# A change to a kernel

A Trainium2 kernel in raw Bass. Each change is traced through the code before it is run; then its result is given, and at the end why.

## The inputs

From the reference program:

~~~python
kernel_name = 'mk_xattn_ffn_d4_seqx_r8_94c0ba'
~~~

The reference program's inputs, by name, type and shape:

~~~text
x: float32 [32, 64, 128]
ctx_1024: float32 [32, 64, 128]
L0_xattn_ln1_g: float32 [128]
L0_xattn_ln1_b: float32 [128]
L0_xattn_ln2_g: float32 [128]
L0_xattn_ln2_b: float32 [128]
L0_xattn_Wq: float32 [128, 1024]
L0_xattn_Wkv: float32 [128, 2048]
L0_xattn_Wo: float32 [1024, 128]
L0_ffn_ln_gamma: float32 [128]
L0_ffn_ln_beta: float32 [128]
L0_ffn_fc1_q: int32 [128, 512]
L0_ffn_fc1_scales: float32 [1, 512]
L0_ffn_fc1_bias: float32 [512]
L0_ffn_fc2_q: int32 [512, 128]
L0_ffn_fc2_scales: float32 [4, 128]
L0_ffn_fc2_bias: float32 [128]
L1_xattn_Wq: float32 [128, 128]
L1_xattn_bq: float32 [128]
L1_xattn_Wk: float32 [128, 128]
L1_xattn_bk: float32 [128]
L1_xattn_Wv: float32 [128, 128]
L1_xattn_bv: float32 [128]
L1_xattn_Wo: float32 [128, 128]
L1_xattn_bo: float32 [128]
L1_ffn_w_r1: float32 [128, 32]
L1_ffn_b_r1: float32 [32]
L1_ffn_w_r2: float32 [32, 8]
L1_ffn_b_r2: float32 [8]
L1_ffn_w_h1: float32 [128, 32]
L1_ffn_b_h1: float32 [32]
L1_ffn_w_h2: float32 [32, 1]
L1_ffn_b_h2: float32 [1]
L1_ffn_expert_w1: float32 [8, 256, 64]
L1_ffn_expert_b1: float32 [8, 64]
L1_ffn_expert_w2: float32 [8, 64, 384]
L1_ffn_expert_b2: float32 [8, 384]
L1_ffn_w_s1: float32 [256, 64]
L1_ffn_b_s1: float32 [64]
L1_ffn_w_s2: float32 [64, 384]
L1_ffn_b_s2: float32 [384]
L1_ffn_shared_weight: float32 []
L1_ffn_w_f1: float32 [128, 256]
L1_ffn_b_f1: float32 [256]
L1_ffn_w_f2: float32 [256, 128]
L1_ffn_b_f2: float32 [128]
L1_ffn_integration_weight: float32 [128]
L1_ffn_mu: float32 [128]
L2_xattn_Wq: float32 [128, 128]
L2_xattn_bq: float32 [128]
L2_xattn_Wk: float32 [128, 128]
L2_xattn_bk: float32 [128]
L2_xattn_Wv: float32 [128, 128]
L2_xattn_bv: float32 [128]
L2_xattn_Wo: float32 [128, 128]
L2_xattn_bo: float32 [128]
L2_ffn_W_in: float32 [128, 512]
L2_ffn_b_in: float32 [512]
L2_ffn_W_out: float32 [512, 128]
L2_ffn_b_out: float32 [128]
L3_xattn_Wq: float32 [128, 128]
L3_xattn_bq: float32 [128]
L3_xattn_Wk: float32 [128, 128]
L3_xattn_bk: float32 [128]
L3_xattn_Wv: float32 [128, 128]
L3_xattn_bv: float32 [128]
L3_xattn_Wo: float32 [128, 128]
L3_xattn_bo: float32 [128]
L3_ffn_gate_w: float32 [8, 128]
L3_ffn_weight: float32 [8, 128, 128]
~~~

## The kernel

This version passes the check below. Parts that the changes do not touch are left out, as marked.

~~~python
from contextlib import ExitStack
import numpy as np
import concourse.bass as bass
from concourse import mybir
F32 = mybir.dt.float32
BF16 = mybir.dt.bfloat16
I32 = mybir.dt.int32
U32 = mybir.dt.uint32
ALU = mybir.AluOpType
ACT = mybir.ActivationFunctionType
AX = mybir.AxisListType
B, S, D = 32, 64, 128
P = 128
TILES = B * S // P
# ... lines 15 to 23 left out
E, HE = 8, 64
# ... lines 25 to 27 left out
class At:
    def __init__(self, n, pair=None):
        self.n, self.pair = n, pair
    def __sub__(self, k):
        return At(self.n - k, self.pair)
    def times(self, a, b=0):
        v = a * self.n + b
        return v if self.pair is None else self.pair * (2 * a) + v
    def valid(self, tiles):
        return 0 <= self.n < tiles
class Banks:
    def __init__(self):
        self.count = [0] * BANKS
    def plan(self, order, tiles, last):
# ... lines 42 to 48 left out
        fills.per_pair = [sum((b[0] == k) + (b[1] == k) for b in fills.banks.values()) for k in range(BANKS)]
# ... lines 50 to 58 left out
    def bank(self, job, t):
        b = self.banks[job]
        return b[t.n] if isinstance(b, dict) else b[t.n % 2]
    def before(self, job, t, more=0):
# ... lines 63 to 92 left out
CONST, NCONST = pack([("ident", P), ("two", HE), ("head", H2), ("half", 2), ("iota", E), ("m1", P),
                      ("m2", S), ("m3", S), ("sel", EC * P), ("selw", 2 * P)])
def build(nc, A, out, stop=99):
    banks = Banks()
    ctx = ExitStack()
    with ctx:
# ... lines 99 to 105 left out
        x_tok = sb("x_tok", [P, TILES * D])
        lnT = sb("lnT", [P, B * S])
        cT = sb("cT", [P, B * S])
        ctx_tok = sb("ctx_tok", [P, TILES * D])
# ... lines 110 to 175 left out
        psum = ctx.enter_context(nc.psum_tensor("psum", [P, BANKS, 512], F32))
        def ps(k, n=512, m=0):
            return psum[:, k, m:m + n]
# ... lines 179 to 182 left out
        def keep_clock(pe, k, n):
            for _ in range(n):
                nc.tensor.matmul(ps(k, P), ident, ident, start=True, stop=True)
        def filled(eng, plan, job, t):
            eng.wait_ge(full[plan.bank(job, t)], plan.before(job, t, 1))
        def stored(eng, plan, job, t):
            eng.wait_ge(free[plan.bank(job, t)], plan.before(job, t, 2))
# ... lines 190 to 297 left out
        def act_setup(act):
            act.preload_act_table(ACT.Exp)
            for c in range(4):
                filled(act, setup_plan, f"A{c}", T0)
                nc.scalar.activation(sclA[:, 8 * (c // 2) + c % 2:8 * (c // 2) + 8:2, :], ps(c).rearrange("p (h d) -> p h d", h=4), ACT.Copy, scale=1.0 / 8.0).then_inc(free[c], 1)
        def act_setup_rest(act):
            nc.scalar.activation(dv("tanh"), vec("shared"), ACT.Tanh, scale=0.5).then_inc(sw_tanh, 1)
            for n, scale in enumerate((D ** -0.5, DH2 ** -0.5, DH2 ** -0.5)):
                nc.scalar.activation(bqs[:, n:n + 1], vec(f"a{n + 1}_bq"), ACT.Copy, scale=scale).then_inc(bqs_ready, 1)
# ... lines 307 to 364 left out
        class Norm:
# ... lines 366 to 369 left out
            def take(self):
                self.tiles += TILES
                return self.tiles - TILES
# ... lines 373 to 408 left out
        def xt(t):
            return cols(x_tok, t)
        class Tail:
# ... lines 412 to 421 left out
            def add(self, dve, t, job="out", scale=None, stats=True):
# ... lines 423 to 427 left out
                if scale is None:
                    nc.vector.tensor_tensor(xt(t), xt(t), ps(k, P), ALU.add).then_inc(free[k], 1)
                else:
                    nc.vector.scalar_tensor_tensor(out=xt(t), in0=ps(k, P), scalar=scale, in1=xt(t),
# ... lines 432 to 434 left out
            def stats(self, dve, t, job="out"):
                stored(dve, self.plan, job, t)
                self.norm.stats(dve, xt(t), t, self.base)
            def moments(self, dve, t, job="out"):
                stored(dve, self.plan, job, t)
                self.norm.moments(dve, xt(t), t)
# ... lines 441 to 450 left out
            def apply(self, dve, t):
                if not self.double:
                    self.turned(dve, t)
                self.norm.apply(dve, xt(t), t, self.base)
            def add_bias(self, pool, t):
# ... lines 456 to 458 left out
                for k, b in enumerate(self.bias):
# ... lines 460 to 463 left out
                    pool.tensor_tensor(xt(t), xt(t), b, ALU.add).then_inc(self.bias_added, 1)
# ... lines 465 to 478 left out
            def store(self, act, t):
                k = self.plan.bank(self.job, t)
                filled(act, self.plan, self.job, t)
                if self.affine:
                    m = nc.scalar.activation(cols(lnT, t), ps(k, P), ACT.Identity, bias=vec(self.affine + "_b"),
                                             scale=vec(self.affine + "_g"))
                else:
                    m = nc.scalar.activation(cols(lnT, t), ps(k, P), ACT.Copy)
# ... lines 487 to 509 left out
        FULL_STEPS = TILES + 4
        LATE = TILES - C1 // P
# ... lines 512 to 514 left out
        def front_step(order, step):
            return [(kind, step - lag) for kind, lag in order if 0 <= step - lag < TILES]
        def front_jobs(step):
            jobs = [(a0, job, n, FRONT_BANKS[job]) for kind, n in front_step(FRONT_PE, step) for job in FRONT_OUT.get(kind, (kind,))]
# ... lines 519 to 547 left out
        v1, e1, p1, pT1, y1, qk1 = (list(x) for x in zip(*(
# ... lines 549 to 575 left out
        def turn_probs(pe, t, b):
            for half in range(2):
                job = f"t{b}{'ab'[half]}"
                fill(pe, a0, job, t)
                pe.wait_ge(a0_probs, t.times(4, 2 * b + half + 1))
                for j in range(4):
                    m = nc.tensor.transpose(ps(a0.bank(job, t), P, j * P), p0[:, b, 4 * half + j, :], ident)
                m.then_inc(full[a0.bank(job, t)], 1)
        def weigh_keys(pe, t, b):
            for half in range(2):
                job = f"u{b}{'ab'[half]}"
                fill(pe, a0, job, t)
                stored(pe, a0, f"t{b}{'ab'[half]}", t)
                nc.tensor.matmul(ps(a0.bank(job, t)), kvk[:, t.n % 2, b, :], pT0[:, b, 4 * half:4 * half + 4, :],
                                 start=True, stop=True).then_inc(full[a0.bank(job, t)], 1)
        FRONT_CLOCK = {('lat', 0): 2, ('queries', 0): 4, ('turn0', 0): 4, ('pt', 12): 5, ('l1', 13): 6}
        def front_clock(pe, kind, job, t):
            keep_clock(pe, a0.bank(job, t), FRONT_CLOCK.get((kind, t.n), 0))
        def front_pe(pe, kind, n_tile):
# ... lines 595 to 613 left out
            if kind == "score":
                u = t.n % 2
                for b in range(2):
                    for half in range(2):
                        job = f"s{b}{'ab'[half]}"
                        fill(pe, a0, job, t)
                        if b == 0 and half == 0:
                            for c in range(4):
                                stored(pe, a0, f"q{c}", t)
                        for j in range(4):
                            h = 8 * half + 2 * j
# ... lines 625 to 660 left out
            if kind == "pt":
# ... lines 662 to 665 left out
                nc.tensor.transpose(ps(k, P), p1[u], ident).then_inc(full[k], 1)
# ... lines 667 to 713 left out
        def exps(act, t, b):
            for half in range(2):
                filled(act, a0, f"s{b}{'ab'[half]}", t)
            act.wait_ge(a0_max, t.times(2, b + 1))
            for half in range(2):
                k = a0.bank(f"s{b}{'ab'[half]}", t)
                for j in range(4):
                    g = 4 * half + j
# ... lines 722 to 724 left out
        def front_act(act, kind, n_tile):
            t = At(n_tile)
            if kind == "h":
# ... lines 728 to 734 left out
                for c in range(FC):
                    nc.scalar.activation(hT0[:, c, :], ps(k, P, c * P), ACT.Tanh, bias=hb1[:, c:c + 1], scale=0.5)
                    m = nc.scalar.activation(z0[:, c, :], ps(k, P, c * P), ACT.Identity, bias=vec("f0_b1", c))
                m.then_inc(free[k], 1)
            if kind == "qk":
# ... lines 740 to 743 left out
                nc.scalar.activation(qk1[u][:, 0:P], ps(k, P), ACT.Identity, bias=bqs[:, 0:1], scale=D ** -0.5)
# ... lines 745 to 755 left out
            if kind == "pt":
                u, k = a1_slot(t), a0.bank("pt", t)
                filled(act, a0, "pt", t)
                nc.scalar.activation(pT1[u], ps(k, P), ACT.Copy).then_inc(free[k], 1)
            if kind == "turn0":
                k = a0.bank("t0a", t)
                filled(act, a0, "t0a", t)
                nc.scalar.activation(pT0[:, 0, 0:4, :], ps(k), ACT.Copy).then_inc(free[k], 1)
            if kind == "key":
                k = a0.bank("key", t)
                filled(act, a0, "key", t)
                nc.scalar.activation(kvk[:, t.n % 2, :, :], ps(k, 2 * P), ACT.Copy).then_inc(free[k], 1)
            if kind == "lat":
# ... lines 769 to 772 left out
                nc.scalar.activation(kvT[:, u, :, 0:S], ps(k, P).rearrange("p (b k) -> p b k", b=2), ACT.Identity,
                                     bias=vec("ln1_b"), scale=vec("ln1_g"))
                nc.scalar.activation(kvT[:, u, :, S:P], ps(k, P, P).rearrange("p (b k) -> p b k", b=2), ACT.Identity,
                                     bias=vec("ln2_b"), scale=vec("ln2_g")).then_inc(free[k], 1)
            if kind == "lnt":
                tail_a0.store(act, t)
            if kind == "u0":
                for half in range(2):
                    k = a0.bank(f"u0{'ab'[half]}", t)
                    filled(act, a0, f"u0{'ab'[half]}", t)
                    nc.scalar.activation(u0T[:, t.n % 2, 8 * half:8 * half + 8, 0 * S:1 * S],
                                         ps(k).rearrange("p (h q) -> p h q", h=8), ACT.Copy).then_inc(free[k], 1)
            if kind == "l1":
                tail_f0.store(act, t)
            if kind == "turn1":
                k = a0.bank("t1a", t)
                filled(act, a0, "t1a", t)
                nc.scalar.activation(pT0[:, 1, 0:4, :], ps(k), ACT.Copy).then_inc(free[k], 1)
            if kind == "l2":
                tail_a1.store(act, t)
            if kind == "u1":
                for half in range(2):
                    k = a0.bank(f"u1{'ab'[half]}", t)
                    filled(act, a0, f"u1{'ab'[half]}", t)
                    nc.scalar.activation(u0T[:, t.n % 2, 8 * half:8 * half + 8, 1 * S:2 * S],
                                         ps(k).rearrange("p (h q) -> p h q", h=8), ACT.Copy).then_inc(free[k], 1)
        def products_act(act):
            for c in range(4):
                filled(act, a0, f"B{c}", T0)
                nc.scalar.activation(prjB[:, 8 * (c // 2) + c % 2:8 * (c // 2) + 8:2, :], ps(4 + c).rearrange("p (h d) -> p h d", h=4), ACT.Copy) \
# ... lines 803 to 823 left out
        def front_dve(dve, kind, n_tile):
# ... lines 825 to 842 left out
            if kind == "own":
# ... lines 844 to 847 left out
                norm0.stats(dve, xt(t), t, 0)
# ... lines 849 to 861 left out
            if kind == "p":
# ... lines 863 to 866 left out
                nc.vector.tensor_scalar(p1[u], e1[u], sm1[:, u, 2:3], None, ALU.mult).then_inc(a1_probs, 1)
# ... lines 868 to 874 left out
            if kind == "apply":
                norm0.apply(dve, xt(t), t, 0)
# ... lines 877 to 898 left out
        def probs(pool, t, b):
            pool.wait_ge(a0_rsum, t.times(2, b + 1))
            for half in range(2):
                g = slice(4 * half, 4 * half + 4)
# ... lines 903 to 978 left out
        N1 = B * S // C1
# ... lines 980 to 1045 left out
        LAST, PREV = N1 - 1, N1 - 2
        def of_last(kind, arg=None):
# ... lines 1048 to 1083 left out
        def att_steps(order, done=()):
            return [x for step in range(TILES + ATT_LAST) for x in ((kind, step - lag) for kind, lag in order)
                    if 0 <= x[1] < TILES and x not in done]
        def att_plain(order):
            return att_steps([(kind, lag) for kind, lag in order if kind not in ("lnt0", "own", "apply", "root")])
        def att_outputs(kind):
            return {"s": ["s0", "s1", "s2", "s3"], "t": ["t1", "t0"]}.get(kind, [kind])
# ... lines 1091 to 1106 left out
        def of_first(kind, arg=None):
# ... lines 1108 to 1140 left out
        def with_late(order, new, engine):
            n = LATE_TILES.get(new)
# ... lines 1143 to 1156 left out
            order = put(order, new, [x for x in at if x[2] < TILES])
            if engine == "act" and n < TILES:
# ... lines 1159 to 1175 left out
        for i, x in enumerate(pe_order + a2_pe):
            if x[0] == "front":
                jobs = [(a0, job, x[2]) for job in FRONT_OUT.get(x[1], (x[1],))]
            else:
                jobs = [(f1, job, x[1]) for job in (outputs(x) if len(x) == 4 else att_outputs(x[0]))]
            for fills, job, n in jobs:
                k = END_BANKS.get((job, n), ATT_BANKS.get(job)) if i >= turning else len(small_jobs) % BANKS
# ... lines 1183 to 1210 left out
        f1_gap, f1_tanh, f1_onehot, f1_clamped, f1_log, f1_v, f1_xnext, f1_x = (
# ... lines 1212 to 1231 left out
        def f1_pe(pe, x):
# ... lines 1233 to 1235 left out
            def start(job):
                fill(pe, f1, job, t)
                if job == CLOCK_JOBS.get(kind):
                    keep_clock(pe, f1.bank(job, t), F1_CLOCK.get(x, 0))
# ... lines 1240 to 1319 left out
        def f1_act(act, x):
# ... lines 1321 to 1328 left out
            if kind == "K":
                act.wait_ge(f1_gap[n], nth(c, 1, 1))
                nc.scalar.activation(f1_th[:, n, :], f1_d[:, n, 1, :], ACT.Tanh).then_inc(f1_tanh[n], 1)
            if kind == "O":
                k = take("oh")
                nc.scalar.activation(f1_ohT[:, n, :], psum[0:96, k, :].bitcast(BF16)[:, 0:C1], ACT.Copy).then_inc(free[k], 1)
            if kind == "M":
# ... lines 1336 to 1338 left out
                nc.scalar.activation(f1_mask[n][MASKS.index(arg)], ps(k), ACT.Copy).then_inc(free[k], 1)
                stored(act, f1, f"m{it}{arg}", t)
                act.sem_inc(f1_kept, 1)
            if kind == "W":
                for s, job in enumerate(("cwA", "cwB")):
                    k = take(job)
                    nc.scalar.activation(f1_cw[:, n, 1 + s, :], ps(k), ACT.Identity, scale=dv("omsw")).then_inc(free[k], 1)
# ... lines 1346 to 1349 left out
            if kind == "C":
                jobs = [("A", arg), ("B", arg)] + [("s", p) for p in shared_parts(it, arg)]
                for s, p in jobs:
# ... lines 1353 to 1356 left out
                    else:
                        o = f1_tg[:, n, i, :] if p == GATE else f1_ta[n][:, i, :]
                        bias = (dv("hbg") if p == GATE else dv("hba")) if s == "s" else 0.0
                        m = nc.scalar.activation(o, ps(k), ACT.Tanh, bias=bias, scale=0.5)
# ... lines 1361 to 1376 left out
            if kind == "ha":
# ... lines 1378 to 1380 left out
                nc.scalar.activation(f1_lb[:, n, 0, :], ps(k), ACT.Tanh, bias=dv("hbh2"), scale=0.5).then_inc(free[k], 1)
        def f1_dve(dve, x, chain):
# ... lines 1383 to 1386 left out
            def link(m):
                chain[0] += 1
                m.then_inc(f1_chain, 1)
                dve.wait_ge(f1_chain, chain[0])
            if kind == "L":
# ... lines 1392 to 1410 left out
                nc.vector.scalar_tensor_tensor(out=f1_d[:, n, 1, :], in0=f1_d[:, n, 1, :], scalar=-0.5, in1=f1_d[:, n, 0, :],
                                               op0=ALU.add, op1=ALU.mult).then_inc(f1_gap[n], 1)
# ... lines 1413 to 1548 left out
        def f1_over(eng):
            for c in range(N1 - 2, N1):
# ... lines 1551 to 1584 left out
        def keep_keys(act, c, pieces=range(4)):
# ... lines 1586 to 1590 left out
            for h in pieces:
                m = nc.scalar.activation(km3[c][:, :, :, h, :], ps(k).rearrange("p (i b k) -> p i b k", i=TC, b=2), ACT.Identity,
                                         bias=bk3[:, h:h + 1], scale=head4[:, h:h + 1])
                if h == QUAD - 1:
                    m.then_inc(free[k], 1)
        def keep_values(act, c):
# ... lines 1597 to 1599 left out
            nc.scalar.activation(v3[:, c * C1:(c + 1) * C1], ps(k), ACT.Copy).then_inc(free[k], 1)
        def kept(eng, what, t):
            stored(eng, *ahead[what, t.n // TC])
        def attention(n, before, bias, own=None):
# ... lines 1604 to 1620 left out
            def on_pe(pe, kind, n_tile):
                t = At(n_tile)
                if (kind, n, n_tile) in ATT_CLOCK:
                    fill(pe, a, kind, t)
                    keep_clock(pe, a.bank(kind, t), ATT_CLOCK[kind, n, n_tile])
# ... lines 1626 to 1702 left out
            def on_act(act, kind, n_tile):
# ... lines 1704 to 1710 left out
                if kind == "v":
# ... lines 1712 to 1722 left out
                    for r in range(2):
                        rows_ = slice(r * S, (r + 1) * S)
                        m = nc.scalar.activation(Vx[rows_, u, :, r * 9:r * 9 + DH2], x[rows_, :].rearrange("p (g c) -> p g c", c=DH2), ACT.Copy)
                    m.then_inc(done, 1)
                if kind == "ot":
                    k = a.bank("ot", t)
                    filled(act, a, "ot", t)
                    nc.scalar.activation(oT2, ps(k, P), ACT.Copy).then_inc(free[k], 1)
                if kind == "t":
                    u = t.n % 2
                    for i in (1, 0):
                        k = a.bank(f"t{i}", t)
                        filled(act, a, f"t{i}", t)
                        nc.scalar.activation(pT2[:, u, 4 * i:4 * i + 4, :], ps(k), ACT.Copy).then_inc(free[k], 1)
                if kind == "qk":
# ... lines 1738 to 1743 left out
                    nc.scalar.activation(qT2[:, u, :], ps(k, P), ACT.Identity, bias=bqs[:, n - 1:n], scale=DH2 ** -0.5).then_inc(free[k], 1)
# ... lines 1745 to 1750 left out
            def on_dve(dve, kind, n_tile):
                t = At(n_tile)
                if kind == "own":
                    if t.n % TC == 0:
                        stored(dve, f1, "xo", At(t.n // TC))
                    before.norm.stats(dve, xt(t), t, before.base)
# ... lines 1757 to 1820 left out
            def dve_build(dve):
# ... lines 1822 to 1828 left out
                nc.vector.tensor_copy(Vx.rearrange("p u g (r c) -> p (u g) r c", c=9)[:, :, :, DH2],
                                      mat(const, CONST, "half").unsqueeze(1).to_broadcast((P, 4 * HALF, 2))).then_inc(a_built, 2)
# ... lines 1831 to 1869 left out
        LATE_OUT = {"s": ("s0", "s1", "s2", "s3"), "t": ("t1", "t0"), "f3 p": ("p0", "p1")}
        f2, a3, f3 = Fills(), Fills(), Fills()
        LATE_BANKS = {"s0": 0, "s1": 1, "s2": 2, "s3": 3, "ot": 4, "t1": 7, "t0": 6, "qk": 6, "out": 4, "f2 out": 5, "f2 turn": 7, "lnt": 7, "av": 4, "p0": 7, "p1": 6, "f3 gate": 5}
        LATE_JOBS = {"f2 out": "out", "f2 turn": "lnt", "f3 gate": "gate"}
        G3 = ((0, 4), (4, 8), (8, 12), (12, 15), (15, TILES))
        GATE_AT = (12, 17, 21, 23, 25)
        P_AT = (13, 14, 17, 18, 19, 20, 21, 21, 23, 23, 24, 25, 28, 31, 32, 33)
        LATE_PE = [("f3 gate", 0), ("s", 5), ("qk", 4), ("ot", 7), ("t", 6), ("out", 7), ("f3 p", 0), ("f2 out", 2), ("f2 turn", 3), ("av", 6),
                   ("lnt", 8)]
        LATE_ACT = [("qk", 4), ("ot", 7), ("t", 6), ("v", 5), ("f3 p", 0), ("f2 round", 0), ("f2 store", 3), ("s", 5), ("f3 exp", 0), ("lnt", 8)]
        LATE_DVE = [("f3 top", 0), ("max", 5), ("f2 apply", 3), ("tail", 8), ("add", 7), ("s", 5), ("stats a", 7), ("f3 p", 0), ("f2 add", 2),
                    ("rsum", 6), ("stats b", 7), ("f2 stats a", 2), ("av", 6), ("f2 stats b", 2), ("f2 whole", 0), ("f3 weights", 0)]
        LATE_POOL = [("f2 bias", 3), ("f3 pair", 0), ("tail", 7), ("f2 root", 2), ("f3 sum", 0)]
        LATE_STEPS = max(P_AT) + 1
        def late_order(order):
            out = []
            for step in range(LATE_STEPS):
                for kind, lag in order:
                    if kind in ("f3 p", "f3 pair", "f3 sum"):
                        out += [(kind, n) for n in range(TILES) if P_AT[n] == step]
                    elif kind[:3] == "f3 ":
                        out += [(kind, g) for g in range(len(G3)) if GATE_AT[g] == step]
                    elif 0 <= step - lag < TILES:
                        out += [(kind, step - lag)]
            return out
        def plan_late(order):
            jobs, turn = [], 0
            end = order.index(("s", TILES - 1)) + 3
            for i, (kind, n) in enumerate(order):
                fills = f2 if kind[:3] == "f2 " else f3 if kind[:3] == "f3 " else a3
                for job in LATE_OUT.get(kind, (kind,)):
                    k = LATE_BANKS[job]
                    if i > end and kind == "f3 p":
                        k, turn = (5, 7)[turn] if turn < 2 else (0, 1, 2, 3, 5)[(turn - 2) % 5], turn + 1
                    jobs.append((fills, LATE_JOBS.get(job, job), n, k))
# ... lines 1905 to 1917 left out
        def f2_dve_weights(dve, last):
            def link(m):
                f2_link(dve, m)
            have(dve, "w2f")
            for name, w, inv, scale in (("out", wout2, "wout_inv", "wout_scale") if last else ("in", win2t, "win_inv", "win_scale"),):
                link(nc.vector.tensor_reduce(sm(inv), w, AX.X, ALU.max, apply_absolute_value=True))
                link(nc.vector.tensor_scalar(sm(inv), sm(inv), 1e-8, None, ALU.max))
                link(nc.vector.reciprocal(sm(scale), sm(inv)))
                link(nc.vector.tensor_scalar(sm(scale), sm(scale), 127.0, None, ALU.mult))
                link(nc.vector.tensor_scalar(sm(inv), sm(inv), 1.0 / 127.0, None, ALU.mult))
                link(nc.vector.tensor_tensor(w, w, sm(scale).unsqueeze(2).to_broadcast((P, FC, D)), ALU.mult))
# ... lines 1929 to 1936 left out
        PARTS2 = (0, 7, 12, 14, TILES)
# ... lines 1938 to 1942 left out
            def link(m):
                f2_link(dve, m)
# ... lines 1945 to 1996 left out
        def f2_pe_first(pe):
# ... lines 1998 to 2004 left out
            keep_clock(pe, f2s.bank("xmax", T0), 2)
# ... lines 2006 to 2011 left out
            keep_clock(pe, f2h.bank("h00", T0), 1)
# ... lines 2013 to 2020 left out
            largest_row(pe, "h_max", f2h, "hmax", f2_hmax)
            largest_all(pe, "h_max", f2h, "hall", f2_htop)
            form_values(pe, f2h, "V3", T0, 3)
        def f2_act_first(act):
            k = f2s.bank("wt", T0)
            filled(act, f2s, "wt", T0)
            nc.scalar.activation(win2, ps(k), ACT.Copy).then_inc(free[k], 1)
            keep_keys(act, 1, (1, 2, 3))
            keep_values(act, 0)
            act.preload_act_table(ACT.Gelu)
            keep_values(act, 1)
            act.wait_ge(f2_gelu, 1)
            for i in range(CHUNKS):
                for c in range(FC):
                    k = f2h.bank(f"h{i}{c}", T0)
                    filled(act, f2h, f"h{i}{c}", T0)
                    nc.scalar.activation(hid2[:, c, i * C1:(i + 1) * C1], ps(k), ACT.Gelu, bias=vec("f2_bin", c), scale=sm("gelu", c, 1)) \
                        .then_inc(free[k], 1)
                    if i < 2 and c % 2 == 1:
                        keep_keys(act, 2, (2 * i + c // 2,))
            keep_keys(act, 3)
            keep_values(act, 2)
            act.wait_ge(f2_hscale, 1)
        OUT_CLOCK = {0: 5, 1: 3}
        def f2_pe(pe, kind, n_tile):
            t = At(n_tile)
            if kind == "f2 out":
                k = f2.bank("out", t)
                fill(pe, f2, "out", t)
                keep_clock(pe, k, OUT_CLOCK.get(t.n, 0))
                pe.wait_ge(f2_hq, t.times(1, 1))
                for c in range(FC):
                    m = nc.tensor.matmul(ps(k, D), hq2[:, t.n % 2, c, :], wout2[:, c, :], start=c == 0, stop=c == FC - 1)
                m.then_inc(full[k], 1)
            if kind == "f2 turn":
                tail_f2.turn(pe, t)
        def f2_act(act, kind, n_tile):
            t = At(n_tile)
            if kind == "f2 round":
                if t.n >= 2:
                    act.wait_ge(f2_hq, (t - 2).times(1, 1))
                nc.scalar.activation(hr2[:, t.n % 2, :, :], hid2[:, :, t.n * P:(t.n + 1) * P], ACT.Identity, bias=MAGIC, scale=sm("h_scale")).then_inc(f2_rounded, 1)
            if kind == "f2 store":
                tail_f2.store(act, t)
        def f2_dve(dve, kind, n_tile):
            t = At(n_tile)
            if kind == "f2 whole":
                if t.n >= 2:
                    filled(dve, f2, "out", t - 2)
                dve.wait_ge(f2_rounded, t.times(1, 1))
                nc.vector.tensor_scalar(hq2[:, t.n % 2, :, :], hr2[:, t.n % 2, :, :], MAGIC, 32767.0, ALU.subtract, ALU.min).then_inc(f2_hq, 1)
            if kind == "f2 add":
                tail_f2.add(dve, t, scale=sm("h_inv"), stats=False)
            if kind == "f2 apply":
                tail_f2.apply(dve, t)
            if kind == "f2 stats a":
                tail_f2.moments(dve, t)
            if kind == "f2 stats b":
                tail_f2.variance(dve, t)
        def f2_pool(pool, kind, n_tile):
            t = At(n_tile)
            if kind == "f2 root":
                tail_f2.root(pool, t)
            if kind == "f2 bias":
                tail_f2.add_bias(pool, t)
        pe_parts.append(f2_pe_first)
        act_parts.append(f2_act_first)
        dve_parts.append(f2_dve_first)
        tail_a3 = attention(3, tail_f2, [])
        part3 = {"n": B * S}
        def carve3(n):
            part3["n"] += n
            assert part3["n"] <= NW1S
            return w1f[:, part3["n"] - n:part3["n"]]
        prod3 = w0q[:, :, :].bitcast(F32).rearrange("p u (e d) -> p u e d", e=4)
        pair3 = f0w1[:, :].rearrange("p (u d) -> p u d", u=2)
        sum3 = f0w2[:, :, :].rearrange("p c d -> p (c d)").rearrange("p (u a d) -> p u a d", u=2, a=2)
        lg3, m3, w3, oh3 = (carve3(TILES * E).rearrange("p (t e) -> p t e", e=E) for _ in range(4))
        ix3 = carve3(TILES * E).bitcast(U32).rearrange("p (t e) -> p t e", e=E)
        ixf3 = carve3(TILES * 2).rearrange("p (t k) -> p t k", k=2)
# ... lines 2101 to 2107 stand in the diff
                if n == 0:
                    have(pe, "w3f")
                fill(pe, f3, "gate", At(n))
                keep_clock(pe, k, GATE_CLOCK.get(n, 0))
                for i in range(*G3[n]):
                    lnT_of(pe, tail_a3, At(i))
# ... lines 2114 to 2123 stand in the diff
            return next(g for g, (a, b) in enumerate(G3) if a <= n < b)
        def f3_act(act, kind, n):
            if kind == "f3 exp":
# ... lines 2127 to 2132 stand in the diff
                if n >= 2:
                    act.wait_ge(f3_pair, n - 1)
                for e in range(4):
                    m = nc.scalar.activation(prod3[:, n % 2, e, :], ps(k, D, e * D), ACT.Copy, scale=w3[:, n, e:e + 1])
                m.then_inc(free[k], 1)
        def f3_dve(dve, kind, n, count):
            def link(m):
                count[0] += 1
                m.then_inc(f3_step, 1)
                dve.wait_ge(f3_step, count[0])
            if kind == "f3 top":
                a, b = G3[n]
                r, n_ = slice(a, b), b - a
                k = f3.bank("gate", At(n))
                filled(dve, f3, "gate", At(n))
                nc.vector.tensor_copy(lg3[:, r, :], ps(k, n_ * E, a * E)).then_inc(free[k], 1)
                stored(dve, f3, "gate", At(n))
                for i in range(a, b):
                    m = nc.vector.max(m3[:, i, :], lg3[:, i, :])
                link(m)
                nc.vector.tensor_tensor(gap3[:, r], m3[:, r, 1], m3[:, r, 0], ALU.subtract).then_inc(f3_gap, 1)
                for i in range(a, b):
                    m = nc.vector.max_index(ix3[:, i, :], m3[:, i, :], lg3[:, i, :])
                link(m)
                link(nc.vector.tensor_copy(ixf3[:, r, :], ix3[:, r, 0:2]))
                iota = mat(const, CONST, "iota").unsqueeze(1).to_broadcast((P, n_, E))
                for j, o in enumerate((w3, oh3)):
                    m = nc.vector.tensor_tensor(o[:, r, :], iota, ixf3[:, r, j:j + 1].to_broadcast((P, n_, E)), ALU.is_equal)
                link(m)
            if kind == "f3 weights":
                r, n_ = slice(*G3[n]), G3[n][1] - G3[n][0]
                dve.wait_ge(f3_exp, n + 1)
                link(nc.vector.tensor_scalar(w03[:, r], ex3[:, r], 1.0, None, ALU.add))
                link(nc.vector.reciprocal(w03[:, r], w03[:, r]))
                link(nc.vector.tensor_tensor(w13[:, r], ex3[:, r], w03[:, r], ALU.mult))
                for o, w in ((w3, w03), (oh3, w13)):
                    m = nc.vector.tensor_tensor(o[:, r, :], o[:, r, :], w[:, r].unsqueeze(2).to_broadcast((P, n_, E)), ALU.mult)
                link(m)
                nc.vector.tensor_tensor(w3[:, r, :], w3[:, r, :], oh3[:, r, :], ALU.add).then_inc(f3_weights, 1)
                dve.wait_ge(f3_weights, n + 1)
            if kind == "f3 p":
                u, k = n % 2, f3.bank("p1", At(n))
# ... lines 2175 to 2191 stand in the diff
            half = pair3[:, u, :]
            if kind == "f3 pair":
# ... lines 2194 to 2201 stand in the diff
                pool.wait_ge(f3_y, n + 1)
                pool.tensor_tensor(xt(At(n)), half[:, 0:D], half[:, D:2 * D], ALU.add).then_inc(f3_added, 1)
        def late_pe_run(pe):
            for kind, n in late_order(LATE_PE):
                if kind[:3] == "f2 ":
                    f2_pe(pe, kind, n)
                elif kind[:3] == "f3 ":
                    f3_pe(pe, kind, n)
                else:
                    last_tiles["pe"](pe, kind, n)
        def late_act_run(act):
            for kind, n in late_order(LATE_ACT):
                if kind[:3] == "f2 ":
                    f2_act(act, kind, n)
                    if (kind, n) == ("f2 round", 3):
                        act.preload_act_table(ACT.Exp)
                elif kind[:3] == "f3 ":
                    f3_act(act, kind, n)
                else:
                    last_tiles["act"](act, kind, n)
        def late_dve_run(dve):
            count = [0]
            for kind, n in late_order(LATE_DVE):
                if kind[:3] == "f2 ":
                    f2_dve(dve, kind, n)
                elif kind[:3] == "f3 ":
                    f3_dve(dve, kind, n, count)
                else:
                    last_tiles["dve"](dve, kind, n)
        def late_pool_run(pool):
            for kind, n in late_order(LATE_POOL):
                if kind[:3] == "f2 ":
                    f2_pool(pool, kind, n)
                elif kind[:3] == "f3 ":
                    f3_pool(pool, kind, n)
                else:
                    last_tiles["pool"](pool, kind, n)
        pe_parts.append(late_pe_run)
        act_parts.append(late_act_run)
        dve_parts.append(late_dve_run)
        pool_parts.append(late_pool_run)
        out_stored = sem("out_stored")
        STORES = 4
        def sp_store(sp):
            for i in range(STORES):
                n = TILES // STORES
                sp.wait_ge(f3_added, n * (i + 1))
                sp.dma_start(out[:, i * n * D:(i + 1) * n * D], x_tok[:, i * n * D:(i + 1) * n * D]).then_inc(out_stored, 16)
            sp.wait_ge(out_stored, 16 * STORES)
        sp_parts.append(sp_store)
        block = ctx.enter_context(nc.Block())
        @block.sync
        def _(sp):
            for part in sp_parts:
                part(sp)
        @block.tensor
        def _(pe):
            for part in pe_parts:
                part(pe)
        @block.scalar
        def _(act):
            for part in act_parts:
                part(act)
        @block.vector
        def _(dve):
            for part in dve_parts:
                part(dve)
        @block.gpsimd
        def _(pool):
            for part in pool_parts:
                part(pool)
def _tokens(a):
    return np.ascontiguousarray(np.asarray(a).reshape(TILES, P, D).transpose(1, 0, 2).reshape(P, TILES * D))
def _columns(at, n, blocks):
    a = np.zeros((P, n), np.float32)
    for name, block in blocks.items():
        s, w = at[name]
        block = np.asarray(block).reshape(-1, w)
        a[:block.shape[0], s:s + w] = block
    return a
# ... lines 2282 to 2284 left out
def _constants():
# ... lines 2286 to 2294 left out
    return _columns(CONST, NCONST, {
        "ident": np.eye(P), "two": (p[:, None] % S == np.arange(S)[None, :]), "head": (p[:, None] // DH2 == np.arange(H2)[None, :]),
        "half": (p[:, None] // S == np.arange(2)[None, :]), "iota": np.tile(np.arange(E), (P, 1)),
# ... lines 2298 to 2301 left out
def kernel(**i):
# ... lines 2303 to 2344 left out
    out = nc.dram_tensor("out_0", (P, TILES * D), F32, kind="ExternalOutput").ap()
# ... lines 2346 to 2348 left out
    return np.ascontiguousarray(got.reshape(P, TILES, D).transpose(1, 0, 2)).reshape(B, S, D)
~~~

## The check

Each version is built for the chip and then run in the instruction-level simulator with its race detector on. The run must end, and the outputs must be finite and agree with the reference within bounds. A version can fail by a data race, a semaphore race, a deadlock, NaN or inf, wrong values, a read of memory that it has not written, or a refusal by the build. The simulator fills memory that was never written with NaN and refuses most reads of bytes that still belong to an earlier tile. The race detector takes semaphore waits and drains, with what follows from them, as order. Queue order serves between TensorE's matmuls and transposes, except in the row-tile case below; on another engine it does not order a compute instruction's write after an earlier compute instruction's read, whatever the distance. It also counts as data races, when nothing orders them, two engines on one PSUM bank and 32-partition quadrant, reads included; two matmuls from different row tiles of one tiling mode into one bank and quadrant; and two Pool instructions in which different Q7 cores both read or both write the same 16 partitions, the cores being counted from each operand's start partition. A wait on an engine's compute instruction covers its earlier compute instructions. Most reads of SBUF or PSUM bytes last written under another tensor's name are refused, padding included.

## Change 1, to the kernel above

~~~diff
--- before.py
+++ after.py
@@ -2101,7 +2101,10 @@
         gap3, ex3, w03, w13 = (carve3(TILES) for _ in range(4))
         f3_step, f3_gap, f3_exp, f3_weights, f3_pair, f3_y, f3_chain, f3_added = (
             sem(f"f3_{x}") for x in ("step", "gap", "exp", "weights", "pair", "y", "chain", "added"))
-        GATE_CLOCK, PRODUCT_CLOCK = {0: 3, 1: 5}, {}
+        GATE_CLOCK = {0: 3, 1: 5}
+        FIVE = 8
+        f3_fifth, f3_last = f1_gap
+        GAPS = N1 // 2
         def f3_pe(pe, kind, n):
             if kind == "f3 gate":
                 k = f3.bank("gate", At(n))
@@ -2114,10 +2117,9 @@
                     m = nc.tensor.matmul(ps(k, E, i * E), cols(lnT, At(i)), mat(w3f, W3F, "gate"), start=True, stop=True)
                 m.then_inc(full[k], 1)
             if kind == "f3 p":
-                for i in range(2):
+                for i in ((1, 0) if n >= FIVE else (0, 1)):
                     k = f3.bank(f"p{i}", At(n))
                     fill(pe, f3, f"p{i}", At(n))
-                    keep_clock(pe, k, PRODUCT_CLOCK.get(n, 0) if i == 0 else 0)
                     nc.tensor.matmul(ps(k), cols(lnT, At(n)), mat(w3f, W3F, "w")[:, i * 512:(i + 1) * 512], start=True, stop=True) \
                         .then_inc(full[k], 1)
         def group_of(n):
@@ -2127,6 +2129,11 @@
                 act.wait_ge(f3_gap, n + 1)
                 nc.scalar.activation(ex3[:, slice(*G3[n])], gap3[:, slice(*G3[n])], ACT.Exp).then_inc(f3_exp, 1)
             if kind == "f3 p":
+                if n >= FIVE:
+                    filled(act, f3, "p1", At(n))
+                    act.wait_ge(f3_weights, group_of(n) + 1)
+                    act.wait_ge(f3_added, n - 1)
+                    nc.scalar.activation(sum3[:, n % 2, 1, :], ps(f3.bank("p1", At(n)), D), ACT.Copy, scale=w3[:, n, 4:5]).then_inc(f3_fifth, 1)
                 k = f3.bank("p0", At(n))
                 filled(act, f3, "p0", At(n))
                 act.wait_ge(f3_weights, group_of(n) + 1)
@@ -2175,17 +2182,27 @@
                 filled(dve, f3, "p1", At(n))
                 if n >= 2:
                     dve.wait_ge(f3_added, n - 1)
-                for e in range(4):
-                    o, w = sum3[:, u, e % 2, :], w3[:, n, 4 + e:5 + e]
-                    if e > 1:
+                for e in range(int(n >= FIVE), 4):
+                    a = (e + int(n >= FIVE)) % 2
+                    o, w = sum3[:, u, a, :], w3[:, n, 4 + e:5 + e]
+                    if n >= FIVE and e == 1:
+                        dve.wait_ge(f3_fifth, GAPS + n - FIVE + 1)
+                    if n >= FIVE and e == 3:
+                        dve.wait_ge(f3_chain, 2 * FIVE + n - FIVE + 1)
+                    if n < FIVE and e > 1:
                         dve.wait_ge(f3_chain, 2 * n + e - 1)
-                    if e == 1:
+                    if n < FIVE and e == 1:
                         m = nc.vector.tensor_scalar(o, ps(k, D, e * D), w, None, ALU.mult)
                     else:
-                        m = nc.vector.scalar_tensor_tensor(out=o, in0=ps(k, D, e * D), scalar=w, in1=o if e else xt(At(n)), op0=ALU.mult, op1=ALU.add)
+                        m = nc.vector.scalar_tensor_tensor(out=o, in0=ps(k, D, e * D), scalar=w, in1=xt(At(n)) if e == int(n >= FIVE) else o, op0=ALU.mult, op1=ALU.add)
                     if e < 2:
                         m.then_inc(f3_chain, 1)
                 m.then_inc(free[k], 1)
+                if n == TILES - 1:
+                    stored(dve, f3, "p1", At(n))
+                    link(nc.vector.tensor_tensor(sum3[:, u, 0, :], sum3[:, u, 0, :], sum3[:, u, 1, :], ALU.add))
+                    dve.wait_ge(f3_pair, n + 1)
+                    nc.vector.tensor_tensor(xt(At(n)), sum3[:, u, 0, :], pair3[:, u, 0:D], ALU.add).then_inc(f3_added, 1)
         def f3_pool(pool, kind, n):
             u = n % 2
             p = prod3[:, u, :, :].rearrange("p e d -> p (e d)")
@@ -2194,8 +2211,11 @@
                 stored(pool, f3, "p0", At(n))
                 if n >= 2:
                     pool.wait_ge(f3_added, n - 1)
-                pool.tensor_tensor(half, p[:, 0:2 * D], p[:, 2 * D:4 * D], ALU.add).then_inc(f3_pair, 1)
-            if kind == "f3 sum":
+                pool.tensor_tensor(half, p[:, 0:2 * D], p[:, 2 * D:4 * D], ALU.add).then_inc(f3_pair if n < TILES - 1 else f3_last, 1)
+                if n == TILES - 1:
+                    pool.wait_ge(f3_last, GAPS + 1)
+                    pool.tensor_tensor(half[:, 0:D], half[:, 0:D], half[:, D:2 * D], ALU.add).then_inc(f3_pair, 1)
+            if kind == "f3 sum" and n < TILES - 1:
                 pool.wait_ge(f3_pair, n + 1)
                 stored(pool, f3, "p1", At(n))
                 pool.tensor_tensor(half, half, sum3[:, u, :, :].rearrange("p a d -> p (a d)"), ALU.add).then_inc(f3_y, 1)
~~~

### Trace

1. Hunks in diff order.
- (a) `PRODUCT_CLOCK` goes. `FIVE = 8` comes, `f3_fifth, f3_last = f1_gap` reuses two semaphores, and `GAPS = N1 // 2`.
- (b) PE "f3 p" fills p1 before p0 for n >= 8 and loses a `keep_clock`.
- (c) ACT "f3 p", n >= 8: reads p1 columns 0:128, scales by `w3[:, n, 4:5]`, writes `sum3[:, n % 2, 1, :]`, increments `f3_fifth`.
- (d) DVE "f3 p", n >= 8: e runs 1..3 with swapped halves and new waits on `f3_fifth` and `f3_chain`. Tile 15 gets a final sum into `xt`.
- (e) Pool pair 15 increments `f3_last`, then folds `half` and increments `f3_pair`. Sum 15 is skipped.

2. Hunk (a): do the reused semaphores stand at `GAPS`? `v3[:, c * C1:(c + 1) * C1]` takes a whole `ps(k)` of 512 columns, so C1 = 512, N1 = 2048/512 = 4 and GAPS = 2. `f1_gap[n]` gets `.then_inc(f1_gap[n], 1)` from DVE in kind "L", and ACT waits for `nth(c, 1, 1)`. With two slots and four chunks each ends at 2. The definitions of `nth` and the list are left out; the printed increment and wait agree with one per chunk. ACT has waited for the slot's last value in kind "K" before adding to `f3_fifth`. Pool's addition to `f3_last` follows DVE's late work through `f3_added`. No old increment remains loose.

3. `keep_clock(pe, k, PRODUCT_CLOCK.get(...))` always had count 0, so its removal issues nothing different.

4. Hunk (b): does the swap upset bank counts? `P_AT` puts n = 5 at step 20, and ("s", 15) is also at step 20; ot 13, t 14 and out 13 bring the index to `end`, so rotation starts at n = 5. Banks (p0, p1): 5: (5, 7); 6: (0, 1); 7: (2, 3); 8: (5, 0); 9: (1, 2); 10: (3, 5); 11: (0, 1); 12: (2, 3); 13: (5, 0); 14: (1, 2); 15: (3, 5). Within one tile the two banks always differ, so each bank's own order of fills is that of the plan. The counts in `before` hold.

5. Hunk (c), PSUM: can ACT and DVE read bank p1 together? For n >= 8 DVE's first read is e = 1, after `dve.wait_ge(f3_fifth, GAPS + n - FIVE + 1)`. Trip 8 waits 3, trip 11 waits 6, trip 15 waits 10; on top of the earlier 2, ACT has given 1, 4 and 8. DVE starts only after ACT's read has completed. PE refills the bank after `free[k]`, incremented by e = 3, which is behind that wait, so ACT's read is covered as well.

6. ACT's write of `sum3[:, u, 1, :]`: who used it for n - 2? Pool's sum read it, and `f3_added` reaches n - 1 after that sum. Trip 8 waits 7, given by tile 6; trip 15 waits 14, given by tile 13. DVE's own accesses of n - 2 lie before Pool's `stored(pool, f3, "p1", ...)`. `w3` is covered by `act.wait_ge(f3_weights, group_of(n) + 1)`. A PSUM read with an SBUF fp32 output is legal on ScalarE.

7. Hunk (d), chains. n < 8: e = 0 writes half 0 from `xt`, e = 1 half 1, and e = 2 and 3 wait 2n + 1 and 2n + 2, as before; eight tiles give 16. n = 8: e = 1 gives a = 0, `in1=xt`, weight 5, and chain becomes 17. e = 2 gives a = 1 on ACT's product, weight 6. e = 3 gives a = 0 and waits 16 + 1 = 17. At n = 12 the wait is 21, at n = 15 it is 24, and eight single increments reach 24. Experts 4 to 7 and the residual each enter once. The DRAIN alone would not make this read-after-write safe (the Trainium skill, VectorE: DVE Perf Modes), but e = 3 has the semaphore wait. e = 2 reads ACT's bytes behind the `f3_fifth` wait.

8. Can the new waits close a cycle? Step 23 holds tiles 8 and 9.
- ACT 8 needs `f3_added` 7 and ACT 9 needs 8; tiles 6 and 7 are summed in Pool's step 21.
- Pool runs pair 8, pair 9, sum 8, sum 9. Pair 9 needs ACT 9, which needs no sum of tile 8.
- DVE runs top 3, tail 15, p 8, p 9, weights 3. Weights 3 needs ACT's exp 3, behind ACT 9, which does not need DVE 9. Gate 3 uses tiles 12 to 14, whose lnt stores are by step 22.
- ACT 10 at step 24 needs `f3_added` 9, from sum 8, reachable after DVE 8.
- Gate 4 at step 25 refills bank 5 after DVE frees p1 of 10. DVE 10 needs ACT 10, which does not depend on gate 4. Tiles 12 to 15 come one per step, each needing sum n - 2.
No cycle appears. PE fills p1 first, as ACT now asks.

9. Tile 15 on Pool: pair 15 writes p0 + p2 and p1 + p3 into `half` and raises `f3_last` to 3. The wait `GAPS + 1` = 3 puts the in-place fold behind it. Both operands of the fold start at partition 0, so the cores keep their own partitions. `f3_pair` had 15 from tiles 0..14 and becomes 16 only with the fold. The skipped sum removes `f3_y` = 16, for which no printed line waits; sum 14 waits 15.

10. Tile 15 on DVE: `stored(dve, f3, "p1", At(n))` waits for e = 3, covering e = 1 and e = 2, so both halves and the read of `xt` are settled. `link` waits for the added halves. `dve.wait_ge(f3_pair, n + 1)` waits 16, the fold. The output is residual plus eight weighted products, only grouped differently. All operands are SBUF at partition 0.

11. `f3_added` now has two incrementing engines. Could DVE's increment come before Pool's fifteenth? Sum 14 is in Pool's step 32 and pair 15 in step 33; DVE's wait for the fold covers Pool's earlier instructions, the `xt(14)` add included. So 15 precedes 16. SP waits 4, 8, 12 and 16, and the last store sees tiles 12 to 15 complete. Waits on lower values have `n - 1` at most 14, all Pool's. This count closes.

12. Weighing: no printed line leaves a fault. The riskiest new access is ACT's read of bank p1 beside DVE, closed by the `f3_fifth` wait at e = 1. What remains uncertain is the left-out counting of `f1_gap` and any other user of it. The version is expected to pass.

Verdict before the run: it passes the check (chance of passing: 88 in 100).

### Result

The version passed the check.

## Why change 1 passed

A near version failed with a data race:

~~~text
PsumBankConflict: PSUM bank conflict (core 0): DVE READ(psum) and the earlier Activation READ(psum) both use PSUM bank 0, partitions 0-31, and nothing orders them: the earlier instruction is Activation instruction #1239 and engine DVE is only synchronized with Activation instructions through #1238.
Prior Instruction I-8445 : ACT Activation wait:S[f3_added]>=7 out=[dt.float32@f0w2_set+128:[[512, 128], [1, 128]]] in=[dt.float32@psum_set:[[4096, 128], [1, 128]], 0, dt.float32@w1f_set+2372:[[3976, 128], [1, 1]], 0] func=ActivationFunctionType.Copy  update:S[f1_gap0]++1
[cut]
~~~

From that version to this one:

~~~diff
--- before.py
+++ after.py
@@ -2186,5 +2186,5 @@
                     a = (e + int(n >= FIVE)) % 2
                     o, w = sum3[:, u, a, :], w3[:, n, 4 + e:5 + e]
-                    if n >= FIVE and e == 2:
+                    if n >= FIVE and e == 1:
                         dve.wait_ge(f3_fifth, GAPS + n - FIVE + 1)
                     if n >= FIVE and e == 3:
~~~

The riskiest place is the p1 bank, which two engines now read for n >= 8. ACT reads columns 0:128 (`ps(f3.bank("p1", At(n)), D)`), and DVE's first read, e = 1, takes columns 128:256 of the same bank. `filled(dve, f3, "p1", At(n))` orders DVE only after PE. What separates the readers is `dve.wait_ge(f3_fifth, GAPS + n - FIVE + 1)`, placed under `e == 1`: for n = 8 it waits 3, which is 2 from the earlier `f1_gap` use plus ACT's increment.

The near version had that wait under `e == 2`. That still protected the data dependence, since e = 2 is the instruction that reads ACT's `sum3` half, but e = 1 had already read the bank. Its message names this: DVE READ and Activation READ on bank 0. The ACT instruction waits `S[f3_added]>=7`, so n = 8, writes `f0w2_set` and increments `f1_gap0`. The bank plan gives tile 8 p1 = 0. The DVE instruction is cut from the message; it is likely the e = 1 read.

The deciding rule stands in the check's text and the message. The Trainium skill's page PSUM — Partial Sum Buffer agrees: two engines on one bank and quadrant collide on the chip, ScalarE read against VectorE read included, even at disjoint columns.

The trace in hindsight. The forecast was right. Step 5 decided it: it asked whether ACT and DVE can read bank p1 together and closed it with the `f3_fifth` wait before e = 1. Step 4's p1 = 0 for tile 8 matches the near version's message. Recounted, the waits 3, 6 and 10, the chain values 17, 21 and 24, and the `f3_pair` and `f3_added` totals of 16 hold. 

Step 2 rested in part on left-out lines, such as the definition of `nth`. The pass settles, for the simulator, that the reused counts fit `GAPS`, that no semaphore race arises and that no cycle forms among the late waits of step 8. It says nothing of the chip, where this version was not run.

To carry over. When part of a PSUM bank's evacuation moves to a second engine, check that semaphore waits, or what follows from them, order the two engines' reads of one bank and 32-partition quadrant, whichever engine reads first and even for disjoint columns; a wait merely before the instruction that uses the moved result does not do that.
